# A change to a kernel

A Trainium2 kernel in raw Bass. Each change is traced through the code before it is run; then its result is given, and at the end why.

## The inputs

The reference program's inputs, by name, type and shape:

~~~text
x: float32 [8, 64, 1024]
ctx_2048: float32 [8, 1601, 1024]
mask_BxSx4224_bf0: bool [8, 64, 2112]
L0_xattn_wq: float32 [1024, 1024]
L0_xattn_wk: float32 [1024, 1024]
L0_xattn_wv: float32 [1024, 1024]
L0_xattn_wo: float32 [1024, 1024]
L0_attn_w_qkv: float32 [3072, 1024]
L0_attn_w_out: float32 [1024, 1024]
L0_ffn_Wg: float32 [8, 1024, 1024]
L0_ffn_Wu: float32 [8, 1024, 1024]
L0_ffn_Wd: float32 [8, 1024, 1024]
L0_ffn_Wr: float32 [1024, 8]
L0_ffn_temperature: float32 [1]
~~~

## The kernel

This version passes the check below. Parts that the changes do not touch are left out, as marked.

~~~python
import concourse.bass as bass
from concourse import mybir
from contextlib import ExitStack
F32 = mybir.dt.float32
F32R = mybir.dt.float32r
BF16 = mybir.dt.bfloat16
I32 = mybir.dt.int32
ALU = mybir.AluOpType
ACT = mybir.ActivationFunctionType
AX = mybir.AxisListType
P = 128
B, QL, D, KV = 8, 64, 1024, 1601
C = D // P
TOK = B * QL
TT = TOK // P
H, DH = 16, 64
NE, F = 8, 1024
HALF = 512
# ... lines 19 to 21 left out
KFULL = 3 * HALF
# ... lines 23 to 42 left out
CAP = 256
NT = CAP // P
ITEMS = 2 * NE
assert NT * P == CAP and 2 * CAP == TOK
ROPE = 3 * DH
LIST = 5
ROUTE = CAP + NE + NE * NE + 3 * TT
SCALE = 1.0 / 32.0
HEAD_SCALE = 0.125
CENTER = 0.36787944117144233
LOWER = 0.21231792754821915
UPPER = 0.5
def released():
    silent, table = 0, []
    def unit(sem, value):
        nonlocal silent
        if sem is None:
# ... lines 60 to 91 left out
class Steps:
    def __init__(self, engine, sem):
        self.engine, self.sem, self.n, self.k, self.i, self.per = engine, sem, 0, 0, 0, 0
    def done(self, ins):
        ins.then_inc(self.sem, 1)
        self.k += 1
    def wait(self):
        self.engine.wait_ge(self.sem, self.n + self.k + self.per * self.i)
# ... lines 100 to 104 left out
def perceiver_block(nc, x_d, ctx_d, keys_d, tail_d, w_d, wr_d, temp_d, ident_d, rope_d, route_d, count_d, out_d):
    with ExitStack() as ctx:
        def sb(name, shape, dt=F32):
            return ctx.enter_context(nc.sbuf_tensor(name, shape, dt))
        def sem(name):
            return ctx.enter_context(nc.semaphore(name))
# ... lines 111 to 114 left out
        ps = ctx.enter_context(nc.psum_tensor("ps", [P, 8, HALF], F32))
# ... lines 116 to 130 left out
        small = sb("small", [P, 15, TT * NE])
        item_w = sb("item_w", [P, TT, ITEMS])
        item_slot = sb("item_slot", [P, TT, ITEMS])
        meta = sb("meta", [P, 1 + NE], I32)
# ... lines 135 to 150 left out
        dve_step = sem("dve_step")
# ... lines 152 to 183 left out
        hp_ready = sem("hp_ready")
        hpt_ready = sem("hpt_ready")
        hpt_evac = sem("hpt_evac")
        ho_ready = sem("ho_ready")
        ho_hi = sem("ho_hi")
        ho_split = sem("ho_split")
        wr_hi_done = sem("wr_hi_done")
        wr_split = sem("wr_split")
        logits_ready = sem("logits_ready")
        z_ready = sem("z_ready")
        ez_ready = sem("ez_ready")
        dist_ready = sem("dist_ready")
        edist_ready = sem("edist_ready")
        silu_done = sem("silu_done")
        rope_loaded = sem("rope_loaded")
        route_loaded = sem("route_loaded")
# ... lines 200 to 206 stand in the diff
        list_summed = sem("list_summed")
        list_ready = sem("list_ready")
        target_ready = sem("target_ready")
        gathered = [sem(f"gathered{n}") for n in range(NT)]
        rows_turned = sem("rows_turned")
        xg_hi = sem("xg_hi")
        xg_done = sem("xg_done")
        gu_ready = sem("gu_ready")
        h_split = sem("h_split")
        y_ready = sem("y_ready")
        y_done = sem("y_done")
        scattered = sem("scattered")
        pool_passed = sem("pool_passed")
        meta_ready = sem("meta_ready")
        with ExitStack() as phase:
# ... lines 222 to 229 left out
            cols = pb("cols", [QL, 4, 2])
            mx, nb, sums, rinv = (cols[:, j, :] for j in range(4))
# ... lines 232 to 234 left out
            temp = small[:, 14, 31:32]
# ... lines 236 to 243 left out
            hmx, hsum, hinv = (heads[:, j, :] for j in range(3))
            rope_a, rope_b = sc[:, 0, :].rearrange("p (s n) -> p s n", s=2), sc[:, 1, :].rearrange("p (s n) -> p s n", s=2)
            xn2 = sc[:, :, :]
        with ExitStack() as phase:
            with ExitStack() as early:
                def eb(name, shape, dt=F32):
                    return early.enter_context(nc.sbuf_tensor(name, shape, dt))
                rows = eb("rows", [P, NT, D])
                y = eb("y", [P, NT, D])
                sel = eb("sel", [P, TT, CAP], BF16)
                token_w = eb("token_w", [P, TT, ITEMS, LIST], BF16)
                item_list = eb("item_list", [P, TT, LIST], BF16)
                listed = eb("listed", [P, NT, LIST])
                slot_token = eb("slot_token", [P, NT])
                slot_w = eb("slot_w", [P, NT])
# ... lines 259 to 269 stand in the diff
            earlier_expert = route_c[:, CAP + NE:CAP + NE + NE * NE]
            token_id, token_p, token_t = (route_c[:, CAP + NE + NE * NE + j * TT:CAP + NE + NE * NE + (j + 1) * TT]
                                          for j in range(3))
        silu = xq[:, TT * D:TT * D + 2 * CAP].rearrange("p (s n) -> p s n", s=2)
        xg = act_hi
        def xn_rows(n, t):
            if n == 2 and t >= 2:
                return qkt[:, :, :].rearrange("p (s c) n -> p s (c n)", s=2)[:, t - 2, :]
            return (xn1 if n == 0 else xn2)[:, t % 2, :]
        v = x
        free = released()
        release = {"gu_ready": gu_ready, "y_ready": y_ready, "out_ready": out_ready, "unit_used": unit_used,
                   "s_ready": s_ready, "o_ready": o_ready}
        assert len(free) == U_FFN + NE * PER_EXPERT
        block = ctx.enter_context(nc.Block())
        @block.sync
        def _(sp):
            def load(k, src, per=0, i=0, dst=None):
                if k >= RING:
                    sp.wait_ge(lo_done, k - RING + 1 + per * i)
                sp.dma_start(raw[:, k % RING, :] if dst is None else dst, src).then_inc(landed[k % RING], 16)
            def load_keys(k, b, per=0, i=0, first=False):
# ... lines 292 to 295 left out
                if first:
# ... lines 297 to 317 left out
            load_keys(U_KEYS0, 0, first=True)
# ... lines 319 to 330 left out
            sp.wait_ge(meta_ready, 1)
            more = sp.value_load(meta[0:1, 0:1], min_val=0, max_val=NE)
            with sp.If(more > 0):
                with sp.Fori(0, more) as j:
                    e = sp.value_load(meta[0:1, bass.ds(j + 1, 1)], min_val=0, max_val=NE - 1)
# ... lines 336 to 338 left out
        def _(pool):
# ... lines 340 to 360 left out
            pool.dma_start(count_c[:, :], count_d).then_inc(count_loaded, 16)
# ... lines 362 to 365 left out
            def gather(e):
                pool.wait_ge(list_ready, e + 1)
                pool.sem_inc(pool_passed, 1)
                pool.wait_ge(x_norm_stored, 16 * TT)
                for n in range(NT):
                    pool.indirect_dma_start(rows[:, n, :], None, x_norm_d,
                                            bass.IndirectOffsetOnAxis(ap=source[:, n:n + 1], axis=0))\
                        .then_inc(gathered[n], 16)
            def scatter(e):
                for g in range(2):
                    for n in range(NT):
# ... lines 377 to 379 left out
                        pool.indirect_dma_start(out_d.rearrange("t (g d) -> (t g) d", g=2),
                                                bass.IndirectOffsetOnAxis(ap=target[:, g, n:n + 1], axis=0),
                                                y[:, n, g * HALF:(g + 1) * HALF], None, compute_op=ALU.add)\
                            .then_inc(scattered, 16)
            gather(0)
            for e in range(NE):
                if e + 1 < NE:
                    gather(e + 1)
                scatter(e)
            pool.wait_ge(scattered, 64 * NE + 16)
            pool.wait_ge(meta_ready, 1)
            more = pool.value_load(meta[0:1, 0:1], min_val=0, max_val=NE)
            with pool.If(more > 0):
                with pool.Fori(0, more) as j:
                    gather(j + NE)
                    scatter(j + NE)
                    pool.wait_ge(scattered, 64 * j + (64 * (NE + 1) + 16))
        TURN_BANK = 2
        LIST_BANK = 5
        Y_BANK = (6, 2)
        LN_BANK = 4
        LOGITS_BANK = 3
        TQ_BANK, S_BANK, HO_BANK = 2, 6, 4
        P_BANK = (6, 6, 2, 6)
        KEY_LAST, VALUE_LAST = "keys", "values"
        def part(buf, k, kind):
            if kind == KEY_LAST:
                return buf[:, k % RING, 0:C * (KTAIL + QL)]
            if kind == VALUE_LAST:
                return buf[0:KREM, k % RING, :]
            return buf[:, k % RING, :]
        def kind_of(pos):
            return {6: KEY_LAST, 13: VALUE_LAST}.get(pos % PER_BATCH)
        @block.scalar
        def _(act):
            def split(k, per=0, i=0, kind=None, used=None):
                act.wait_ge(landed[k % RING], 16 * (per // RING) * i + 16 * (k // RING + 1))
# ... lines 417 to 472 left out
            def step(s, i=0, loop=False, nxt=True):
                per = 2 * PER_BATCH if loop else 0
                k0 = U_KEYS0 + 7 + PER_BATCH * s
                for pos in range(0 if nxt else 7, PER_BATCH):
# ... lines 477 to 487 left out
                    if pos == (4 if nxt else 7):
                        if not nxt:
                            ot_hi(s - 1, s - 1)
                        for h, (a, e) in enumerate(((0, 8), (8, NCH))):
# ... lines 492 to 553 left out
            act.activation(small[:, 14, 30:31], eps[:, :], ACT.Exp)
# ... lines 555 to 586 left out
            act.activation(small[:, 14, 29:30], eps[:, :], ACT.Exp).then_inc(y_done, 1)
            act.wait_ge(z_ready, 1)
            act.activation(small[:, 1, :], small[:, 0, :], ACT.Exp, scale=-1.0).then_inc(ez_ready, 1)
            act.wait_ge(dist_ready, 1)
            act.activation(small[:, 5, :], small[:, 4, :], ACT.Exp, scale=-1.0 / 0.1).then_inc(edist_ready, 1)
            act.activation(small[:, 6, :], small[:, 4, :], ACT.Exp, scale=-1.0 / 0.3).then_inc(edist_ready, 1)
            def turned_hi(e):
                for b in range(4):
                    act.wait_ge(rows_turned, 4 * e + (b + 1))
                    act.activation(xg[:, 2 * b:2 * b + 2, 0:CAP],
                                   ps[:, TURN_BANK + b, :].rearrange("p (c n) -> p c n", c=2),
                                   ACT.Copy).then_inc(xg_hi, 1)
            def item(e, u0, first, more):
                if first:
# ... lines 601 to 603 left out
                for k in range(PER_EXPERT):
                    if more or k + AHEAD < PER_EXPERT:
                        split(u0 + k + AHEAD, PER_EXPERT, e, used=(gu_ready, 8 * e + 1) if k == 0 else None)
                    if k < 8:
                        act.wait_ge(gu_ready, 8 * e + (k + 1))
                        act.activation(silu[:, k % 2, :], ps[:, k % 2, 0:CAP], ACT.Silu).then_inc(silu_done, 1)
                    if k == 7 and more:
                        turned_hi(e + 1)
                    if k in (9, 11):
                        g = (k - 9) // 2
                        act.wait_ge(target_ready, e + 1)
                        for n in range(NT):
# ... lines 616 to 622 left out
            act.wait_ge(meta_ready, 1)
            more = act.value_load(meta[0:1, 0:1], min_val=0, max_val=NE)
            with act.If(more > 0):
                with act.Fori(0, more) as j:
                    item(j + NE, U_FFN, True, False)
        @block.vector
        def _(dve):
            steps = Steps(dve, dve_step)
            def split(k, per=0, i=0, kind=None):
                dve.wait_ge(hi_done, k + 1 + per * i)
                dve.tensor_tensor(part(lo, k, kind), part(raw, k, kind), part(hi, k, kind),
                                  ALU.subtract).then_inc(lo_done, 1)
            def moments(t):
                for h in range(2):
                    steps.done(dve.bn_stats(stats[:, t, h, :], x[:, t, h * HALF:(h + 1) * HALF]))
                steps.wait()
                dve.bn_aggr(mv[:, t, :], stats[:, t, :, :].rearrange("p h n -> p (h n)")).then_inc(stats_ready, 1)
            def normalise(n, t):
                dve.wait_ge(std_ready, TT * n + t + 1)
                steps.done(dve.reciprocal(rstd[:, t:t + 1], std[:, t:t + 1]))
                steps.wait()
                if t >= 2 and n < 2:
                    dve.wait_ge(ln_turned, 2 * TT * n + 2 * (t - 2) + 2)
                dve.tensor_scalar(xn_rows(n, t), x[:, t, :], mv[:, t, 0:1], rstd[:, t:t + 1],
                                  ALU.subtract, ALU.mult).then_inc(xn_ready, 1)
            def transposed_lo(n, t):
                for h in range(2):
                    j = 2 * t + h
                    to = (slice(None), slice(4 * h, 4 * h + 4), slice(t * P, (t + 1) * P))
                    dve.wait_ge(ln_hi, 2 * TT * n + j + 1)
                    dve.tensor_tensor(act_lo[to], ps[:, LN_BANK + j % 4, :].rearrange("p (c n) -> p c n", c=4),
                                      act_hi[to], ALU.subtract).then_inc(ln_lo, 1)
# ... lines 655 to 667 left out
            dve.tensor_tensor(wr_lo[:, :, :], wr_raw[:, :, :], wr_hi[:, :, :], ALU.subtract).then_inc(wr_split, 1)
# ... lines 669 to 691 left out
            def q_lo(s, b, i=0):
                dve.wait_ge(q_hi_done, s + 1 + 2 * i)
                dve.tensor_tensor(qs[:, s % 2, :, QL:P], q[:, b, :, :], qs[:, s % 2, :, 0:QL],
                                  ALU.subtract).then_inc(q_split, 1)
            def score_add(s, j, i=0):
                n = 4 * s + j
                w = HALF if j < 3 else KTAIL + QL
                at = j * HALF if j < 3 else KFULL - 1
# ... lines 700 to 702 left out
                dve.tensor_tensor(S[0:QL, s % 2, at:at + w], ps[0:QL, j, 0:w], lorow[:, j % 2, 0:w],
                                  ALU.add).then_inc(s_evac, 1)
            def row_max(s, i=0):
                dve.wait_ge(s_evac, 4 * s + 4 + 8 * i)
                steps.done(dve.tensor_reduce(mx[:, s % 2:s % 2 + 1], S[0:QL, s % 2, :], AX.X, ALU.max))
                steps.wait()
                dve.tensor_scalar(nb[:, s % 2:s % 2 + 1], mx[:, s % 2:s % 2 + 1], -SCALE, None,
                                  ALU.mult).then_inc(negmax_ready, 1)
            def ot_lo(s, b, i=0):
                dve.wait_ge(ot_hi_done, s + 1 + 2 * i)
                dve.tensor_tensor(act_lo[:, :, bass.ds(b * QL, QL)], ps[:, 6, :].rearrange("p (c n) -> p c n", c=C),
                                  act_hi[:, :, bass.ds(b * QL, QL)], ALU.subtract).then_inc(ot_split, 1)
            def step(s, i=0, loop=False, nxt=True):
                per = 2 * PER_BATCH if loop else 0
                k0 = U_KEYS0 + 7 + PER_BATCH * s
                for pos in range(0 if nxt else 7, PER_BATCH):
# ... lines 719 to 729 left out
                    if pos == (4 if nxt else 7):
                        if not nxt:
                            ot_lo(s - 1, s - 1)
                        for h, (a, e) in enumerate(((0, 8), (8, NCH))):
                            dve.wait_ge(pt_hi_done, 2 * s + h + 1 + 4 * i)
                            dve.tensor_tensor(pt[:, a:e, QL:P],
                                              ps[:, 4 + h, 0:(e - a) * QL].rearrange("p (k n) -> p k n", n=QL),
                                              pt[:, a:e, 0:QL], ALU.subtract).then_inc(pt_split, 1)
# ... lines 738 to 741 left out
                    if pos == 13:
                        dve.wait_ge(olo_ready, s + 1 + 2 * i)
                        dve.tensor_tensor(O[:, :], ps[0:QL, 6:8, :].rearrange("p a n -> p (a n)"), olo[:, :],
                                          ALU.add).then_inc(o_evac, 1)
                        steps.done(dve.reciprocal(rinv[:, s % 2:s % 2 + 1], sums[:, s % 2:s % 2 + 1]))
                        dve.wait_ge(o_evac, s + 1 + 2 * i)
                        steps.wait()
                        dve.tensor_scalar(O[:, :], O[:, :], rinv[:, s % 2:s % 2 + 1], None,
                                          ALU.mult).then_inc(o_norm, 1)
# ... lines 751 to 762 left out
            with dve.Fori(0, 3) as i:
                steps.loop(i, 4)
                step(1, i, True)
                step(2, i, True)
                steps.end(3)
# ... lines 768 to 770 left out
            def add(base, out, bank, g, t):
                dve.wait_ge(out_ready, out + g * TT + t + 1)
                to = x[:, t, g * HALF:(g + 1) * HALF]
                dve.tensor_tensor(to, ps[:, bank, :], to, ALU.add).then_inc(evacuated, 1)
            def add_and_norm(n, base, out, bank):
                for t in range(TT):
                    add(base, out, bank(t), 1, t)
# ... lines 778 to 784 left out
            for t in range(TT):
                add(O_WO, O_WO, t, 0, t)
# ... lines 787 to 791 left out
            cos8 = cos_t.unsqueeze(1).to_broadcast([P, 8, DH])
            sin4 = sin_t.rearrange("p (n w) -> p n w", w=2)
            def rope(g, t, i):
                n = 4 * g + t
                bank = 4 * g + t
# ... lines 797 to 799 left out
                steps.done(dve.tensor_tensor(a.rearrange("p (h d) -> p h d", d=DH),
                                             ps[:, bank, :].rearrange("p (h d) -> p h d", d=DH), cos8, ALU.mult))
                pw = ps[:, bank, :].rearrange("p (h n w) -> p h n w", n=DH // 2, w=2)
                bw = b.rearrange("p (h n w) -> p h n w", n=DH // 2, w=2)
                for w in range(2):
                    steps.done(dve.tensor_tensor(bw[:, :, :, w], pw[:, :, :, 1 - w],
                                                 sin4[:, :, w].unsqueeze(1).to_broadcast([P, 8, DH // 2]), ALU.mult))
                steps.wait()
                dve.tensor_tensor(qk[:, t, bass.ds(i * D + g * HALF, HALF)], a, b, ALU.add).then_inc(evacuated, 1)
# ... lines 809 to 816 left out
            def heads_scores(t):
                dve.wait_ge(hs_ready, t + 1)
                s3 = sc[:, t % 2, :].rearrange("p (h n) -> p h n", n=DH)
                dve.scalar_tensor_tensor(out=s3, in0=ps[:, S_BANK:S_BANK + 2, :].rearrange("p a (c n) -> p (a c) n", n=DH),
                                         scalar=HEAD_SCALE, in1=mask_t.unsqueeze(1).to_broadcast([P, H, DH]),
                                         op0=ALU.mult, op1=ALU.add).then_inc(hs_used, 1)
                dve.wait_ge(hs_used, t + 1)
                steps.done(dve.tensor_reduce(hmx, s3, AX.X, ALU.max))
                steps.wait()
                dve.tensor_tensor(s3, s3, hmx.unsqueeze(2).to_broadcast([P, H, DH]),
                                  ALU.subtract).then_inc(hs_shifted, 1)
            def heads_norm(t):
                s3 = sc[:, t % 2, :].rearrange("p (h n) -> p h n", n=DH)
                dve.wait_ge(hs_exp, t + 1)
                steps.done(dve.tensor_reduce(hsum, s3, AX.X, ALU.add))
                steps.wait()
                steps.done(dve.reciprocal(hinv, hsum))
                steps.wait()
                dve.tensor_tensor(s3, s3, hinv.unsqueeze(2).to_broadcast([P, H, DH]),
                                  ALU.mult).then_inc(hp_ready, 1)
            def heads_out(t):
                dve.wait_ge(ho_hi, t + 1)
                to = [a[:, :, t * P:(t + 1) * P].rearrange("p c (b n) -> p b c n", b=2) for a in (act_lo, act_hi)]
                dve.tensor_tensor(to[0], ps[:, HO_BANK:HO_BANK + 2, :].rearrange("p b (c n) -> p b c n", c=C), to[1],
                                  ALU.subtract).then_inc(ho_split, 1)
            def add_out(g, t):
                if g == 0:
                    dve.wait_ge(x_mid_loaded[t], 16)
                add(E_WOUT, O_WOUT, t % 2, g, t)
# ... lines 846 to 860 left out
            split(U_WOUT + 3)
            add_out(0, 1)
            heads_out(3)
            add_out(0, 2)
            add_out(0, 3)
            split(U_FFN)
            split(U_FFN + 1)
            add_and_norm(2, E_WOUT, O_WOUT, lambda t: t % 2)
            split(U_FFN + 2)
            def sm(j):
                return small[:, j, :]
            def sm3(j):
                return small[:, j, :].rearrange("p (t e) -> p t e", e=NE)
            def dep(ins):
                steps.done(ins)
# ... lines 876 to 997 stand in the diff
                    dve.tensor_tensor(xg[:, 2 * b:2 * b + 2, CAP:2 * CAP],
                                      ps[:, TURN_BANK + b, :].rearrange("p (c n) -> p c n", c=2),
                                      xg[:, 2 * b:2 * b + 2, 0:CAP], ALU.subtract).then_inc(xg_done, 1)
            def item(e, u0, first, more):
                if first:
                    for k in range(AHEAD):
                        split(u0 + k, PER_EXPERT, e)
                    build_list(e, bass.ds(e, 1))
                    take_list(e)
                    turned_lo(e)
                take_target(e)
                for k in range(PER_EXPERT):
                    if more or k + AHEAD < PER_EXPERT:
                        split(u0 + k + AHEAD, PER_EXPERT, e)
                    if k < 8:
                        dve.wait_ge(silu_done, 8 * e + (k + 1))
                        steps.done(dve.tensor_tensor(silu[:, k % 2, :], ps[:, k % 2, CAP:2 * CAP],
                                                     silu[:, k % 2, :], ALU.mult))
                        steps.wait()
                        steps.done(dve.tensor_copy(h_hi[:, k, :], silu[:, k % 2, :]))
                        steps.wait()
                        dve.tensor_tensor(h_lo[:, k, :], silu[:, k % 2, :], h_hi[:, k, :],
                                          ALU.subtract).then_inc(h_split, 1)
                    if k == 1 and more:
                        build_list(e + 1, bass.ds(e + 1, 1))
                    if k == 3 and more:
# ... lines 1024 to 1029 stand in the diff
                item(e, U_FFN, False, True)
                steps.end(NE - 1)
            item(NE - 1, U_FFN, False, False)
            more = dve.value_load(meta[0:1, 0:1], min_val=0, max_val=NE)
            with dve.If(more > 0):
                with dve.Fori(0, more) as j:
                    steps.loop(j, 22)
                    item(j + NE, U_FFN, True, False)
                    steps.end(0)
        @block.tensor
        def _(pe):
            def unit_ready(k, per=0, i=0):
                pe.wait_ge(lo_done, k + 1 + per * i)
            def three(out, a_hi, a_lo, b_hi, b_lo, first, last):
                pe.matmul(out, a_hi, b_hi, start=first, stop=False)
                pe.matmul(out, a_hi, b_lo, start=False, stop=False)
# ... lines 1046 to 1058 left out
            def stationary_unit(k, out, wait, per=0, i=0):
                unit_ready(k, per, i)
                for j in range(2):
                    wait(j)
                    for c in range(C):
                        at = slice(j * D + c * P, j * D + (c + 1) * P)
                        ins = three(ps[:, out(j), :], hi[:, k % RING, at], lo[:, k % RING, at],
                                    act_hi[:, c, :], act_lo[:, c, :], c == 0, c == C - 1)
                    yield ins
            def projection(u0, base, first_bank=4, per=0, i=0, out_per=0, before=lambda half, t: None):
                for g in range(2):
                    bank = (first_bank + 4 * g) % 8
                    for half in range(2):
# ... lines 1072 to 1074 left out
                        for t in range(TT):
# ... lines 1076 to 1079 left out
                            for c in range(4):
                                cc = 4 * half + c
                                rows = slice(t * P, (t + 1) * P)
                                cols = slice(c * HALF, (c + 1) * HALF)
                                ins = three(ps[:, bank + t, :], act_hi[:, cc, rows], act_lo[:, cc, rows],
                                            hi[:, k % RING, cols], lo[:, k % RING, cols], cc == 0, cc == C - 1)
# ... lines 1086 to 1089 left out
            def chunk(u0, out, g, t, bank):
                for half in range(2):
                    k = u0 + 2 * g + half
                    unit_ready(k)
                    for c in range(4):
                        cc = 4 * half + c
                        rows = slice(t * P, (t + 1) * P)
                        cols = slice(c * HALF, (c + 1) * HALF)
                        ins = three(ps[:, bank, :], act_hi[:, cc, rows], act_lo[:, cc, rows],
                                    hi[:, k % RING, cols], lo[:, k % RING, cols], cc == 0, cc == C - 1)
# ... lines 1100 to 1103 left out
            for k in range(2 * RING):
# ... lines 1105 to 1107 left out
                for j, ins in enumerate(stationary_unit(k, lambda j: (2 * k + j) % 4, bank_free)):
                    ins.then_inc(out_ready, 1)
            projection(U_V, O_V)
            def score_block(s, u, i=0, per=0):
# ... lines 1112 to 1123 left out
                for c in range(n):
                    cc = 4 * (u % 2) + c
                    for b, buf in enumerate((hi, lo)):
# ... lines 1127 to 1141 left out
            def step(s, i=0, loop=False, nxt=True):
# ... lines 1143 to 1163 left out
                for u in range(7):
# ... lines 1165 to 1173 left out
                    for j in range(2):
                        kc = 2 * u + j
                        n = P if kc < 12 else (KREM if kc == 12 else QL)
                        for h in range(2):
                            at = slice(j * D + h * HALF, j * D + (h + 1) * HALF)
                            for b, buf in enumerate((hi, lo)):
                                ins = pe.matmul(ps[:, 6 + h, :], pt[0:n, kc, :], buf[0:n, k % RING, at],
# ... lines 1181 to 1278 left out
            def logits(t):
                pe.wait_ge(ln_lo, 4 * TT + 2 * t + 2)
                rows = slice(t * P, (t + 1) * P)
# ... lines 1282 to 1309 left out
            heads_p(3)
            w_chunk(1)
            heads_o(3)
            w_chunk(2)
            w_chunk(3)
            pe.wait_ge(wr_split, 1)
            w_chunk(4)
            w_chunk(5)
            norm(2, 0)
            w_chunk(6)
            norm(2, 1)
            logits(0)
            w_chunk(7)
            norm(2, 2)
            logits(1)
# ... lines 1325 to 1342 stand in the diff
                    for t in range(TT):
                        ins = pe.matmul(ps[:, LIST_BANK, 8 * n:8 * n + LIST], sel[:, t, n * P:(n + 1) * P],
                                        item_list[:, t, :], start=(t == 0), stop=(t == TT - 1))
                ins.then_inc(list_summed, 1)
            def turn_rows(e):
                pe.wait_ge(list_ready, e + 1)
                for n in range(NT):
                    pe.wait_ge(gathered[n], 16 * e + 16)
                for b in range(4):
                    for c in range(2):
                        for n in range(NT):
                            ins = pe.transpose(ps[:, TURN_BANK + b, c * CAP + n * P:c * CAP + (n + 1) * P],
                                               rows[:, n, (2 * b + c) * P:(2 * b + c + 1) * P], ident)
                    ins.then_inc(rows_turned, 1)
            def item(e, u0, first, more):
                if first:
                    pe.wait_ge(y_done, 4 * e + 1)
                    list_item(e)
                    turn_rows(e)
                pe.wait_ge(xg_done, 4 * e + 4)
                for f in range(8):
# ... lines 1364 to 1367 left out
                    elif f == 0:
                        pe.wait_ge(routed, 1)
                    for j in range(2):
                        for c in range(C):
                            at = slice(j * D + c * P, j * D + (c + 1) * P)
                            ins = three(ps[:, f % 2, j * CAP:(j + 1) * CAP], hi[:, k % RING, at], lo[:, k % RING, at],
                                        xg[:, c, 0:CAP], xg[:, c, CAP:2 * CAP], c == 0, c == C - 1)
                    ins.then_inc(gu_ready, 1)
                    if f == 2 and more:
                        list_item(e + 1)
                if more:
                    pe.wait_ge(y_done, 4 * e + 1)
                    turn_rows(e + 1)
                for g in range(2):
                    for half in range(2):
                        k = u0 + 8 + 2 * g + half
                        if g == 0:
                            pe.wait_ge(h_split, 8 * e + 4 * (half + 1))
                        elif half == 0 and more:
                            pe.wait_ge(xg_done, 4 * e + 8)
                        if half == 0:
                            pe.wait_ge(y_done, 4 * e + 1)
                        unit_ready(k, PER_EXPERT, e)
                        for n in range(NT):
                            for c in range(4):
                                cc = 4 * half + c
                                rows_of = slice(n * P, (n + 1) * P)
                                cols = slice(c * HALF, (c + 1) * HALF)
                                ins = three(ps[:, Y_BANK[g] + n, :], h_hi[:, cc, rows_of], h_lo[:, cc, rows_of],
                                            hi[:, k % RING, cols], lo[:, k % RING, cols], cc == 0, cc == C - 1)
                            if half == 1:
# ... lines 1399 to 1405 stand in the diff
            item(NE - 1, U_FFN, False, False)
            pe.wait_ge(meta_ready, 1)
            more = pe.value_load(meta[0:1, 0:1], min_val=0, max_val=NE)
            with pe.If(more > 0):
                with pe.Fori(0, more) as j:
                    item(j + NE, U_FFN, True, False)
def kernel(**inputs):
    import numpy as np
    import concourse.bacc as _bacc
    from concourse.bass_utils import run_bass_kernel_spmd as _run
    g = {k: np.asarray(v) for k, v in inputs.items()}
    def stationary(w):
        return w.reshape(C, P, -1, P).transpose(2, 1, 0, 3).reshape(-1, P, D)
    def pairs(a, b):
        return np.stack([a, b], axis=2).reshape(-1, P, UNIT)
    def moving(w):
# ... lines 1422 to 1424 left out
    units = [pairs(wq[0::2], wq[1::2]), pairs(wk[0::2], wk[1::2]), moving(g["L0_xattn_wv"].T),
             moving(g["L0_xattn_wo"].T)]
    units += [moving(qkv[:, n].reshape(D, D).T) for n in (0, 2, 1)]
    units.append(moving(g["L0_attn_w_out"].T))
    for e in range(NE):
        units.append(pairs(stationary(g["L0_ffn_Wg"][e]), stationary(g["L0_ffn_Wu"][e])))
        units.append(moving(g["L0_ffn_Wd"][e]))
# ... lines 1432 to 1444 left out
    route[:, 0:CAP] = np.arange(CAP)
    route[:, CAP:CAP + NE] = np.arange(NE)
    at = CAP + NE + NE * NE
    route[:, CAP + NE:at] = (np.arange(NE)[None, :] < np.arange(NE)[:, None]).reshape(-1)
    route[:, at + TT:at + 2 * TT] = np.arange(P)[:, None]
    route[:, at + 2 * TT:at + 3 * TT] = P * np.arange(TT)[None, :]
    route[:, at:at + TT] = route[:, at + TT:at + 2 * TT] + route[:, at + 2 * TT:at + 3 * TT]
    count = np.ones((P, 2 * P), np.float32)
    count[:, 0:P] = np.arange(P)[:, None] < np.arange(P)[None, :]
    arrays = {
# ... lines 1455 to 1464 left out
        "count": count,
    }
    arrays = {k: np.ascontiguousarray(v) for k, v in arrays.items()}
    nc = _bacc.Bacc("TRN2", target_bir_lowering=False, num_devices=1)
    args = [nc.dram_tensor(k, v.shape, F32, kind="ExternalInput").ap() for k, v in arrays.items()]
# ... lines 1470 to 1473 left out
~~~

## The check

Each version is built for the chip and then run in the instruction-level simulator with its race detector on. The run must end, and the outputs must be finite and agree with the reference within bounds. A version can fail by a data race, a semaphore race, a deadlock, NaN or inf, wrong values, a read of memory that it has not written, or a refusal by the build. The simulator fills memory that was never written with NaN and refuses most reads of bytes that still belong to an earlier tile.

## Change 1, to the kernel above

~~~diff
--- before.py
+++ after.py
@@ -200,7 +200,8 @@
         count_loaded = sem("count_loaded")
         member_ready = sem("member_ready")
         rank_ready = sem("rank_ready")
-        counts_ready = sem("counts_ready")
+        matrices_ready = sem("matrices_ready")
+        index_summed = sem("index_summed")
         routed = sem("routed")
         x_norm_stored = sem("x_norm_stored")
         sel_built = sem("sel_built")
@@ -259,11 +260,14 @@
                 source = eb("source", [P, NT], I32)
                 target = eb("target", [P, 2, NT], I32)
                 target_w = eb("target_w", [P, NT])
+                count_b = eb("count_b", [P, 3, P], BF16)
+                member_b = eb("member_b", [P, TT * NE], BF16)
             pb("qk_space", [P, TT, 2 * D])
             h_hi = pb("h_hi", [P, C, CAP], F32R)
             h_lo = pb("h_lo", [P, C, CAP], F32R)
             count_c = pb("count_c", [P, 2 * P])
             earlier, ones = count_c[:, 0:P], count_c[:, P:2 * P]
+            earlier_b, later_b, ones_b = (count_b[:, j, :] for j in range(3))
             route_c = pb("route_c", [P, ROUTE])
             places = route_c[:, 0:CAP]
             expert_ids = route_c[:, CAP:CAP + NE]
@@ -876,122 +880,127 @@
                 steps.wait()
             dve.wait_ge(route_loaded, 16)
             dve.wait_ge(temp_loaded, 16)
+            dve.wait_ge(count_loaded, 16)
+            dve.tensor_copy(earlier_b, earlier)
+            dve.tensor_tensor(later_b, ones, earlier, ALU.subtract)
+            dve.tensor_copy(ones_b, ones).then_inc(matrices_ready, 1)
+            for j, column in enumerate((token_p, token_t)):
+                steps.done(dve.tensor_copy(token_w[:, :, :, j], column.unsqueeze(2).to_broadcast([P, TT, ITEMS])))
             dep(dve.reciprocal(temp, temp))
             dve.wait_ge(logits_ready, 1)
             dve.tensor_scalar(sm(0), ps[:, LOGITS_BANK, 0:TT * NE], temp, None, ALU.mult).then_inc(z_ready, 1)
             dve.wait_ge(ez_ready, 1)
             dep(dve.tensor_scalar(sm(2), sm(1), 1.0, None, ALU.add))
             dep(dve.reciprocal(sm(3), sm(2)))
+            steps.done(dve.tensor_scalar(sm(8), sm(3), -1.0, CENTER, ALU.mult, ALU.add))
             dep(dve.tensor_scalar(sm(7), sm(3), LOWER, None, ALU.is_ge))
-            dep(dve.scalar_tensor_tensor(out=sm(7), in0=sm(3), scalar=UPPER, in1=sm(7),
-                                         op0=ALU.is_le, op1=ALU.mult))
-            dep(dve.tensor_scalar(sm(8), sm(3), -1.0, CENTER, ALU.mult, ALU.add))
-            dep(dve.tensor_scalar(sm(9), sm(3), CENTER, None, ALU.subtract))
-            dve.tensor_tensor(sm(4), sm(8), sm(9), ALU.max).then_inc(dist_ready, 1)
-            dve.wait_ge(edist_ready, 2)
-            dep(dve.tensor_tensor(sm(5), sm(5), sm(7), ALU.mult))
-            dep(dve.tensor_reduce(small[:, 10, 0:TT], sm3(5), AX.X, ALU.add))
-            dep(dve.tensor_scalar(small[:, 10, TT:2 * TT], small[:, 10, 0:TT], 1e-8, None, ALU.is_lt))
+            dve.scalar_tensor_tensor(out=sm(4), in0=sm(3), scalar=CENTER, in1=sm(8),
+                                     op0=ALU.subtract, op1=ALU.max).then_inc(dist_ready, 1)
+            dve.wait_ge(dist_ready, 1)
             larger, equal = (silu[:, j, :].rearrange("p (t e j) -> p t e j", e=NE, j=NE) for j in range(2))
-            other = sm3(6).unsqueeze(2).to_broadcast([P, TT, NE, NE])
-            own = sm3(6).unsqueeze(3).to_broadcast([P, TT, NE, NE])
-            steps.done(dve.tensor_tensor(larger, other, own, ALU.is_gt))
-            dep(dve.tensor_tensor(equal, other, own, ALU.is_ge))
+            other = sm3(4).unsqueeze(2).to_broadcast([P, TT, NE, NE])
+            own = sm3(4).unsqueeze(3).to_broadcast([P, TT, NE, NE])
+            steps.done(dve.tensor_tensor(equal, other, own, ALU.is_le))
+            steps.done(dve.tensor_tensor(larger, other, own, ALU.is_lt))
+            steps.wait()
+            steps.done(dve.scalar_tensor_tensor(out=sm(7), in0=sm(3), scalar=UPPER, in1=sm(7),
+                                                op0=ALU.is_le, op1=ALU.mult))
             dep(dve.tensor_tensor(equal, equal, earlier_expert.rearrange("p (e j) -> p e j", j=NE).unsqueeze(1)
                                   .to_broadcast([P, TT, NE, NE]), ALU.mult))
+            steps.done(dve.tensor_reduce(small[:, 10, 0:TT], sm3(7), AX.X, ALU.max))
             dep(dve.tensor_tensor(larger, larger, equal, ALU.max))
+            steps.done(dve.tensor_scalar(small[:, 10, TT:2 * TT], small[:, 10, 0:TT], 0.5, None, ALU.is_lt))
             dep(dve.tensor_reduce(sm3(11), larger, AX.X, ALU.add))
-            dep(dve.scalar_tensor_tensor(out=sm(13), in0=sm(11), scalar=2.0, in1=sm(6),
-                                         op0=ALU.is_lt, op1=ALU.mult))
-            def normalised(j, at):
-                dep(dve.tensor_reduce(small[:, 14, at:at + TT], sm3(j), AX.X, ALU.add))
-                dep(dve.tensor_scalar(small[:, 14, at:at + TT], small[:, 14, at:at + TT], 1e-8, None, ALU.max))
-                dep(dve.reciprocal(small[:, 14, at + TT:at + 2 * TT], small[:, 14, at:at + TT]))
-                dep(dve.tensor_tensor(sm3(j), sm3(j),
-                                      small[:, 14, at + TT:at + 2 * TT].unsqueeze(2).to_broadcast([P, TT, NE]),
-                                      ALU.mult))
-            normalised(13, 0)
-            flag = small[:, 10, TT:2 * TT].unsqueeze(2).to_broadcast([P, TT, NE])
-            dep(dve.tensor_tensor(sm3(13), sm3(13), flag, ALU.mult))
-            dep(dve.tensor_scalar(small[:, 10, 2 * TT:3 * TT], small[:, 10, TT:2 * TT], -1.0, 1.0, ALU.mult, ALU.add))
-            dep(dve.tensor_tensor(sm3(5), sm3(5), small[:, 10, 2 * TT:3 * TT].unsqueeze(2).to_broadcast([P, TT, NE]),
+            none = small[:, 10, TT:2 * TT].unsqueeze(2).to_broadcast([P, TT, NE])
+            dep(dve.scalar_tensor_tensor(out=sm3(13), in0=sm3(11), scalar=2.0, in1=none, op0=ALU.is_lt, op1=ALU.mult))
+            dep(dve.tensor_tensor(sm(0), sm(7), sm(13), ALU.max))
+            dve.tensor_copy(member_b[:, :], sm(0)).then_inc(member_ready, 1)
+            dve.wait_ge(rank_ready, 1)
+            rank3, later3 = (ps[:, j, 0:TT * NE].rearrange("p (t e) -> p t e", e=NE) for j in range(2))
+            dep(dve.tensor_tensor(sm3(1), later3, token_id.unsqueeze(2).to_broadcast([P, TT, NE]), ALU.add))
+            dep(dve.tensor_tensor(sm3(2), rank3, sm3(1), ALU.subtract))
+            dep(dve.tensor_tensor(sm3(2), sm3(2), sm3(0), ALU.mult))
+            dep(dve.tensor_tensor(item_slot[:, :, 0:NE], sm3(1), sm3(2), ALU.add))
+            for t in range(TT):
+                dve.tensor_scalar(sel[:, t, :], places, item_slot[:, t, 0:1], None, ALU.is_equal).then_inc(sel_built, 1)
+            count, number, has = (small[:, 12, j * NE:(j + 1) * NE] for j in range(3))
+            dve.tensor_copy(count, ps[:, 1, TT * NE:TT * NE + NE]).then_inc(routed, 1)
+            dve.wait_ge(index_summed, 1)
+            dep(dve.tensor_copy(listed[:, :, 0:2], ps[:, LIST_BANK, 0:NT * 8].rearrange("p (n k) -> p n k", k=8)
+                                [:, :, 0:2]))
+            dve.tensor_tensor(source[:, :], listed[:, :, 0], listed[:, :, 1], ALU.add).then_inc(list_ready, 1)
+            dve.wait_ge(edist_ready, 2)
+            steps.done(dve.tensor_tensor(sm(5), sm(5), sm(7), ALU.mult))
+            dep(dve.tensor_tensor(sm(6), sm(6), sm(13), ALU.mult))
+            dep(dve.tensor_tensor(sm(5), sm(5), sm(6), ALU.add))
+            dep(dve.tensor_reduce(small[:, 14, 0:TT], sm3(5), AX.X, ALU.add))
+            dep(dve.tensor_scalar(small[:, 14, 0:TT], small[:, 14, 0:TT], 1e-8, None, ALU.max))
+            dep(dve.reciprocal(small[:, 14, TT:2 * TT], small[:, 14, 0:TT]))
+            dep(dve.tensor_tensor(sm3(5), sm3(5), small[:, 14, TT:2 * TT].unsqueeze(2).to_broadcast([P, TT, NE]),
                                   ALU.mult))
-            dep(dve.tensor_tensor(sm(5), sm(5), sm(13), ALU.add))
-            normalised(5, 2 * TT)
-            dve.wait_ge(edist_ready, 2)
-            dve.tensor_scalar(sm(0), sm(5), 0.0, None, ALU.is_gt).then_inc(member_ready, 1)
             def three_parts(items):
-                w, rest = item_w[:, :, items], item_slot[:, :, items]
+                w, rest = item_w[:, :, items], sm3(1)
                 dep(dve.tensor_copy(token_w[:, :, items, 2], w))
                 dep(dve.tensor_tensor(rest, w, token_w[:, :, items, 2], ALU.subtract))
                 dep(dve.tensor_copy(token_w[:, :, items, 3], rest))
                 dep(dve.tensor_tensor(token_w[:, :, items, 4], rest, token_w[:, :, items, 3], ALU.subtract))
-            for j, column in enumerate((token_p, token_t)):
-                steps.done(dve.tensor_copy(token_w[:, :, :, j], column.unsqueeze(2).to_broadcast([P, TT, ITEMS])))
             dep(dve.tensor_copy(item_w[:, :, 0:NE], sm3(5)))
             three_parts(slice(0, NE))
-            dve.wait_ge(member_ready, 1)
-            dve.wait_ge(rank_ready, 1)
-            dve.wait_ge(counts_ready, 1)
-            rank3 = ps[:, 0, 0:TT * NE].rearrange("p (t e) -> p t e", e=NE)
-            dep(dve.tensor_tensor(sm3(1), ps[:, 1, 0:NE].unsqueeze(1).to_broadcast([P, TT, NE]),
-                                  token_id.unsqueeze(2).to_broadcast([P, TT, NE]), ALU.add))
-            dep(dve.tensor_tensor(sm3(1), sm3(1), rank3, ALU.subtract))
-            dep(dve.tensor_tensor(sm3(2), rank3, sm3(1), ALU.subtract))
-            dep(dve.tensor_tensor(sm3(2), sm3(2), sm3(0), ALU.mult))
-            dep(dve.tensor_tensor(item_slot[:, :, 0:NE], sm3(1), sm3(2), ALU.add))
-            def build_list(e, of, later=True):
-                if later:
-                    dve.wait_ge(list_summed, e)
+            dve.tensor_copy(item_list[:, :, :], token_w[:, :, 0:1, :].rearrange("p t a k -> p t (a k)"))\
+               .then_inc(sel_built, 1)
+            dve.wait_ge(list_summed, 1)
+            dep(dve.tensor_copy(listed[:, :, 2:LIST], ps[:, LIST_BANK, 0:NT * 8].rearrange("p (n k) -> p n k", k=8)
+                                [:, :, 2:LIST]))
+            def slot_values():
+                steps.done(dve.tensor_tensor(slot_token[:, :], listed[:, :, 0], listed[:, :, 1], ALU.add))
+                dep(dve.tensor_tensor(slot_w[:, :], listed[:, :, 3], listed[:, :, 4], ALU.add))
+                dep(dve.tensor_tensor(slot_w[:, :], slot_w[:, :], listed[:, :, 2], ALU.add))
+            slot_values()
+            def overflow():
+                dve.wait_ge(routed, 1)
+                dep(dve.tensor_scalar(has, count, float(CAP), None, ALU.is_gt))
+                dep(dve.memset(number[:, 0:1], 0.0))
+                for e in range(NE - 1):
+                    dep(dve.tensor_tensor(number[:, e + 1:e + 2], number[:, e:e + 1], has[:, e:e + 1], ALU.add))
+                one = small[:, 6:8, :].rearrange("p a (x e) -> p (a x) e", e=NE)
+                for j in range(NE):
+                    steps.done(dve.scalar_tensor_tensor(out=one[:, j, :], in0=number, scalar=float(j), in1=has,
+                                                        op0=ALU.is_equal, op1=ALU.mult))
+                steps.wait()
+                over = small[:, 3, :].rearrange("p (t e) -> p t e", e=NE)
+                dep(dve.tensor_scalar(over, item_slot[:, :, 0:NE], float(CAP), None, ALU.subtract))
+                both = small[:, 8:10, :].rearrange("p a (x e) -> p (a x) e", e=NE)
+                for src, to in ((sm3(5), item_w), (over, item_slot)):
+                    for t in range(TT):
+                        dep(dve.tensor_tensor(both, one, src[:, t:t + 1, :].to_broadcast([P, NE, NE]), ALU.mult))
+                        dep(dve.tensor_reduce(to[:, t, NE:ITEMS], both, AX.X, ALU.add))
+                    if to is item_w:
+                        three_parts(slice(NE, ITEMS))
+                dep(dve.tensor_tensor(both, one, expert_ids.unsqueeze(1).to_broadcast([P, NE, NE]), ALU.mult))
+                dep(dve.tensor_reduce(small[:, 10, 1:NE + 1], both, AX.X, ALU.add))
+                dep(dve.tensor_reduce(small[:, 10, 0:1], has, AX.X, ALU.add))
+                dve.tensor_copy(meta[:, :], small[:, 10, 0:NE + 1]).then_inc(meta_ready, 1)
+                dve.wait_ge(meta_ready, 1)
+            def build_list(e, of):
+                dve.wait_ge(list_summed, e)
                 for t in range(TT):
                     dve.tensor_scalar(sel[:, t, :], places, item_slot[:, t, of], None,
                                       ALU.is_equal).then_inc(sel_built, 1)
                 dve.tensor_copy(item_list[:, :, :], token_w[:, :, of, :].rearrange("p t a k -> p t (a k)"))\
                    .then_inc(sel_built, 1)
-            def take_list(e, later=True):
+            def take_list(e):
                 dve.wait_ge(list_summed, e + 1)
                 dep(dve.tensor_copy(listed[:, :, :], ps[:, LIST_BANK, 0:NT * 8].rearrange("p (n k) -> p n k", k=8)
                                     [:, :, 0:LIST]))
-                if later:
-                    dve.wait_ge(rows_turned, 4 * e)
+                dve.wait_ge(rows_turned, 4 * e)
                 dve.tensor_tensor(source[:, :], listed[:, :, 0], listed[:, :, 1], ALU.add).then_inc(list_ready, 1)
-                steps.done(dve.tensor_tensor(slot_token[:, :], listed[:, :, 0], listed[:, :, 1], ALU.add))
-                dep(dve.tensor_tensor(slot_w[:, :], listed[:, :, 3], listed[:, :, 4], ALU.add))
-                dep(dve.tensor_tensor(slot_w[:, :], slot_w[:, :], listed[:, :, 2], ALU.add))
+                slot_values()
             def take_target(e):
                 dve.wait_ge(scattered, 64 * e + 16)
                 for g in range(2):
                     steps.done(dve.tensor_scalar(target[:, g, :], slot_token[:, :], 2.0, float(g), ALU.mult, ALU.add))
                 steps.wait()
                 dve.tensor_copy(target_w[:, :], slot_w[:, :]).then_inc(target_ready, 1)
-            build_list(0, slice(0, 1), False)
-            count, number, has = (small[:, 2, j * NE:(j + 1) * NE] for j in range(3))
-            dve.tensor_copy(count, ps[:, 1, 0:NE]).then_inc(routed, 1)
-            take_list(0, False)
-            dve.wait_ge(routed, 1)
-            dep(dve.tensor_scalar(has, count, float(CAP), None, ALU.is_gt))
-            dep(dve.memset(number[:, 0:1], 0.0))
-            for e in range(NE - 1):
-                dep(dve.tensor_tensor(number[:, e + 1:e + 2], number[:, e:e + 1], has[:, e:e + 1], ALU.add))
-            one = small[:, 6:8, :].rearrange("p a (x e) -> p (a x) e", e=NE)
-            for j in range(NE):
-                steps.done(dve.scalar_tensor_tensor(out=one[:, j, :], in0=number, scalar=float(j), in1=has,
-                                                    op0=ALU.is_equal, op1=ALU.mult))
-            steps.wait()
-            over = small[:, 3, :].rearrange("p (t e) -> p t e", e=NE)
-            dep(dve.tensor_scalar(over, item_slot[:, :, 0:NE], float(CAP), None, ALU.subtract))
-            both = small[:, 8:10, :].rearrange("p a (x e) -> p (a x) e", e=NE)
-            for src, to in ((sm3(5), item_w), (over, item_slot)):
-                for t in range(TT):
-                    dep(dve.tensor_tensor(both, one, src[:, t:t + 1, :].to_broadcast([P, NE, NE]), ALU.mult))
-                    dep(dve.tensor_reduce(to[:, t, NE:ITEMS], both, AX.X, ALU.add))
-                if to is item_w:
-                    three_parts(slice(NE, ITEMS))
-            dep(dve.tensor_tensor(both, one, expert_ids.unsqueeze(1).to_broadcast([P, NE, NE]), ALU.mult))
-            dep(dve.tensor_reduce(small[:, 10, 1:NE + 1], both, AX.X, ALU.add))
-            dep(dve.tensor_reduce(small[:, 10, 0:1], has, AX.X, ALU.add))
-            dve.tensor_copy(meta[:, :], small[:, 10, 0:NE + 1]).then_inc(meta_ready, 1)
-            dve.wait_ge(meta_ready, 1)
             def turned_lo(e):
                 for b in range(4):
                     dve.wait_ge(xg_hi, 4 * e + (b + 1))
@@ -1024,6 +1033,8 @@
                         take_list(e + 1)
                     if k == 7 and more:
                         turned_lo(e + 1)
+                    if k == 8 and not more and not first:
+                        overflow()
             turned_lo(0)
             with dve.Fori(0, NE - 1) as e:
                 steps.loop(e, 22)
@@ -1325,18 +1336,25 @@
             norm(2, 3)
             logits(2)
             logits(3)
+            pe.wait_ge(matrices_ready, 1)
             pe.wait_ge(member_ready, 1)
-            pe.wait_ge(count_loaded, 16)
-            member = small[:, 0, :].rearrange("p (t e) -> p t e", e=NE)
+            member = member_b[:, :].rearrange("p (t e) -> p t e", e=NE)
+            for out, diagonal, pairs in ((0, earlier_b, [(t, u) for t in range(TT) for u in range(t)]),
+                                         (1, later_b, [(t, u) for t in range(TT) for u in range(t + 1, TT)])):
+                pe.matmul(ps[:, out, 0:TT * NE], diagonal, member_b[:, :], start=True, stop=False)
+                for t, u in pairs:
+                    pe.matmul(ps[:, out, t * NE:(t + 1) * NE], ones_b, member[:, u, :],
+                              start=False, stop=(t, u) == pairs[-1])
             for t in range(TT):
-                ins = pe.matmul(ps[:, 1, 0:NE], ones, member[:, t, :], start=(t == 0), stop=(t == TT - 1))
-            ins.then_inc(counts_ready, 1)
-            ins = pe.matmul(ps[:, 0, 0:TT * NE], earlier, small[:, 0, :], start=True, stop=False)
-            for t in range(1, TT):
-                for u in range(t):
-                    ins = pe.matmul(ps[:, 0, t * NE:(t + 1) * NE], ones, member[:, u, :],
-                                    start=False, stop=(t == TT - 1 and u == t - 1))
+                ins = pe.matmul(ps[:, 1, TT * NE:TT * NE + NE], ones_b, member[:, t, :],
+                                start=(t == 0), stop=(t == TT - 1))
             ins.then_inc(rank_ready, 1)
+            def first_list(cols, moving):
+                for n in range(NT):
+                    for t in range(TT):
+                        ins = pe.matmul(ps[:, LIST_BANK, 8 * n + cols.start:8 * n + cols.stop],
+                                        sel[:, t, n * P:(n + 1) * P], moving[:, t, cols], start=(t == 0), stop=(t == TT - 1))
+                return ins
             def list_item(e):
                 pe.wait_ge(sel_built, (TT + 1) * e + (TT + 1))
                 for n in range(NT):
@@ -1399,7 +1417,10 @@
                                 ins.then_inc(y_ready, 1)
                         if half == 0:
                             ins.then_inc(unit_used, 1)
-            list_item(0)
+            pe.wait_ge(sel_built, TT)
+            first_list(slice(0, 2), token_w[:, :, 0, :]).then_inc(index_summed, 1)
+            pe.wait_ge(sel_built, TT + 1)
+            first_list(slice(2, LIST), item_list).then_inc(list_summed, 1)
             turn_rows(0)
             with pe.Fori(0, NE - 1) as e:
                 item(e, U_FFN, False, True)
~~~

### Trace

1. Inventory by hunk, in the diff's order.
- Semaphores: `counts_ready` goes; `matrices_ready` and `index_summed` come.
- Buffers: `count_b` [P,3,P] bf16 (768 bytes a partition) and `member_b` [P,32] bf16 (64 bytes), both in `early`; names `earlier_b`, `later_b`, `ones_b`.
- DVE routing: bf16 matrices, early index columns of `token_w`, top-2 from distances in `sm(4)`, membership, ranks from banks 0 and 1, `sel`, count moved to `small[:,12]`. The list is taken in two parts from bank 5, weights are computed between them, and `overflow()` becomes a function.
- DVE `item`: `overflow()` at k == 8 of the last regular item.
- PE: rank matmuls in bf16 into banks 0 and 1, `first_list`.
- PE prologue: two `first_list` calls replace `list_item(0)`.

2. Space. The `early` buffers are rows 8192, y 8192, sel 2048, token_w 640, plus small ones and the new 832 bytes. That is about 20 KB, and `qk_space`, allocated after `early` closes, is 32768 bytes. The growth therefore fits under the existing peak.

Does the earlier write time hurt? DVE reaches the new copies after `add_and_norm(2, ...)`, which waits for `out_ready` of the last W_out chunks, issued by PE after `heads_o(3)`. The PE reads of q and k are before that. The aliasing declarations themselves are left out.

3. Matrices. `earlier[p,m]` is p < m, so `ones - earlier` is p >= m. As stationary operands they give rank(m) = members before m, and later(m) = members at or after m. Off-diagonal pairs are u < t for bank 0 and u > t for bank 1. Sample t = 0: rank has no extra term, later adds u = 1, 2, 3. Sample t = 3: rank adds 0, 1, 2, later adds none. The sum rank + later equals count, so `later + token_id` equals the old `count + token_id - rank`. The 0/1 values are exact in bf16, and both operands are bf16.

4. Is the written-bit state correct? Bank 0: one start over columns 0:32, then adds to set bits. Bank 1: the same, then the count group starts at columns 32:40. That start clears bits of the bank but leaves the data, and the later group is finished by then. PE writes land in order, so `rank_ready` on the last matmul covers both banks.

5. `matrices_ready` is incremented only by the `ones_b` copy; `earlier_b` and `later_b` carry no increment. Can PE see them stale? The Trainium skill calls VectorE's queue strict FIFO and says a next op does not ordinarily start before the pipe empties, but it also warns that DRAIN is no visibility fence for a same-engine read. PE additionally waits for `member_ready`, whose copy is issued after many waited steps and hence far later. A small risk remains here, depending on how the detector treats completion order.

6. Top-2 arithmetic. `sm(8)` = C - z is done and covered by the wait after `sm(7)`. Then `sm(4)` = max(z - C, C - z), and DVE waits `dist_ready` 1 before reading it. Smaller distance means a larger exponential, so `is_lt` and `is_le` replace `is_gt` and `is_ge`. `equal` and `larger` are finished by `steps.wait()` before use. The reduce into `small[:,10,0:4]` is covered by the dep on `larger` before its reader. ACT writes `sm(5)` and `sm(6)` meanwhile, and DVE touches neither until `edist_ready` 2. One final normalisation of the sum gives the old ratio, since one of the two masks is zero for every token.

7. `sel` and the first list part. Four `sel_built` increments match `pe.wait_ge(sel_built, TT)`. Columns 0 and 1 of `token_w` were covered by the dep after the reciprocal. PE writes bank 5, columns 0:2 and 8:10, then `index_summed` 1. DVE copies those and waits, then `source` increments `list_ready` to 1.

Can the second part collide with that copy? PE waits for `sel_built` 5, produced by the `item_list` copy, which DVE issues after the first `listed` copy completed. That pair is ordered.

8. The second part runs the other way. PE: `first_list(slice(2, LIST), item_list).then_inc(list_summed, 1)`, immediately followed by `turn_rows(0)`. DVE: `dve.wait_ge(list_summed, 1)`, then a read of `ps[:, LIST_BANK, ...]` columns 2:5 and 10:13.

What holds `turn_rows(0)` back? Its waits are `list_ready` >= 1 and `gathered[n]` >= 16. `list_ready` is already 1 from step 7, before this DVE read. The gathers depend on `list_ready` 1 and `x_norm_stored`, not on the second read. With b = 0..3 and TURN_BANK = 2, the transposes write banks 2, 3, 4 and 5. For b = 3, c = 0, n = 0 the write is bank 5, columns 0:128, which contains both 2:5 and 10:13.

9. Is there a hidden edge between that read and b = 3? The loop in `turn_rows` has no wait inside, and the increments of `rows_turned` go outward only. The earlier version took the whole list before incrementing `list_ready`, which ordered exactly this pair. `take_list(e)` for later items still does so: copy `listed`, wait, then `source` with `list_ready`. Only item 0 loses the edge. The DVE read and the PE write share bank 5 and every quadrant, in the same bytes.

In time, twelve transposes into banks 2 to 4 come first, so DVE may usually finish its short copy earlier. That is timing, not order.

10. Remaining places. Banks 0 and 1: `routed` follows the rank reads, and PE waits for it before the first gate matmul. `overflow()` runs outside the loop, so the 22 steps per trip hold: take_list 4, target 2, eight pairs 16. Its `count`, in `small[:,12]`, is untouched by `sm(0..11)`, `sm(13)` and `sm(14)`. `sm(5)` and `item_slot` survive until then. Meta is awaited by every other engine, and none of item 7's work needs it, so no cycle appears.

11. Weighing. Arithmetic, written bits, space and deadlock look sound. The first fault expected is the unordered pair of step 8: DVE's read of bank 5 for `listed[:, :, 2:LIST]` against PE's transpose into bank 5 in `turn_rows(0)`. A race detector that works on ordering should report it whatever the timing. The lone increment of step 5 is a weaker candidate of the same class. The forecast is a data race, with some chance that timing hides it.

Verdict before the run: it fails with a data race (chance of passing: 9 in 100).

### Result

The version failed with a data race.

~~~text
PsumBankConflict: PSUM bank conflict (core 0): PE WRITE(ps) and the earlier DVE READ(ps) both use PSUM bank 5, partitions 0-31, and nothing orders them: the earlier instruction is DVE instruction #519 and engine PE is only synchronized with DVE instructions through #518.
Prior Instruction I-2988 : DVE TensorCopy wait:S[list_summed]>=1 out=[dt.float32@listed_set+2:[[10, 128], [5, 2], [1, 3]]] in=[dt.float32@ps_set+2562:[[4096, 128], [8, 2], [1, 3]]]  update:S[dve_step]++1
Current Instruction I-6748 :  PE Matmult out=[dt.float32@ps_set+2560:[[4096, 128], [1, 128]]] in=[dt.float32@ident_set:[[128, 128], [1, 128]], dt.float32@rows_set+768:[[2048, 128], [1, 128]]] start_tensor_calc=True stop_tensor_calc=True is_transpose=True tile_size=(128, 128) tile_position=(0, 0) 
Prior Instruction Traceback:
  File
~~~

## Trying a fix

Step 8 found this fault. DVE #519 is the `listed[:, :, 2:LIST]` copy, reading from `ps` element 2562; PE's transpose writes 128 columns from 2560, and `rows` offset 768 gives b = 3, c = 0, n = 0. PE's synchronization stops at #518. The traceback is cut.

~~~diff
--- before.py
+++ after.py
@@ -203,4 +203,5 @@
         matrices_ready = sem("matrices_ready")
         index_summed = sem("index_summed")
+        list_taken = sem("list_taken")
         routed = sem("routed")
         x_norm_stored = sem("x_norm_stored")
@@ -950,6 +951,7 @@
                .then_inc(sel_built, 1)
             dve.wait_ge(list_summed, 1)
-            dep(dve.tensor_copy(listed[:, :, 2:LIST], ps[:, LIST_BANK, 0:NT * 8].rearrange("p (n k) -> p n k", k=8)
-                                [:, :, 2:LIST]))
+            dve.tensor_copy(listed[:, :, 2:LIST], ps[:, LIST_BANK, 0:NT * 8].rearrange("p (n k) -> p n k", k=8)
+                            [:, :, 2:LIST]).then_inc(list_taken, 1)
+            dve.wait_ge(list_taken, 1)
             def slot_values():
                 steps.done(dve.tensor_tensor(slot_token[:, :], listed[:, :, 0], listed[:, :, 1], ALU.add))
@@ -1422,4 +1424,5 @@
             pe.wait_ge(sel_built, TT + 1)
             first_list(slice(2, LIST), item_list).then_inc(list_summed, 1)
+            pe.wait_ge(list_taken, 1)
             turn_rows(0)
             with pe.Fori(0, NE - 1) as e:
~~~

`list_taken` rises when the copy completes, and PE waits for it before `turn_rows(0)`, so all four banks are written after the read. The copy needs only `list_summed` 1, which PE has already issued, so no cycle forms. DVE waits on the same semaphore before `slot_values()`; `dve_step` loses one matching increment and count. Risks are one more semaphore and a later fault in `overflow()`, whose printed counts look sound. A pass is likely. Chance of passing: 85 in 100.

The patched version passed the check.

The patch cures the fault: `list_taken` orders the read before `turn_rows(0)`, and the run passed; the patched version was not run on a chip. The wait stands wider than needed, since it also holds the transposes into banks 2 to 4, which could have overlapped the read. The early index half and its gathers are kept. The printed code shows no second place to mend: `take_list` copies all columns before raising `list_ready`.

## Why change 1 failed

The Trainium skill's PSUM page gives the rule: engines must be kept apart by bank and quadrant. Before the change, `take_list(0, False)` copied all five columns and stepped before raising `list_ready`, so that one increment protected the whole list. On a chip nothing orders the pair either: overlap raises `PSUM_COLLISION`, and a late read takes transposed rows; the transposes ahead make a hit uncertain (not run).

The trace in hindsight. Steps 8 and 9 decided it, down to b = 3, c = 0, n = 0 and the lost `list_ready` edge. Recounted: twelve transposes before bank 5; 4 + 2 + 16 = 22 steps; `sel_built` at 4 and then 5; 768 + 64 = 832 bytes. Step 2 leaned on left-out aliasing declarations. Step 5's lone increment of `matrices_ready` stands unchanged in the patched version, so the checker accepts it on the last of three DVE instructions together with PE's wait for `member_ready`, whose copy is issued later on DVE; the pass does not test the lone increment alone, and for a chip that pass settles nothing.

To carry over. When one read is split so that a semaphore fires after its first half, check that no later write to those bytes, and in PSUM no later access of another engine to that bank and quadrant, relied on that semaphore to cover the second half as well.
